# A change to a kernel

A Trainium2 kernel in raw Bass. Each change is traced through the code before it is run; then its result is given, and at the end why.

## The inputs

The reference program's inputs, by name, type and shape:

~~~text
x: float32 [128, 64, 128]
adj: float32 [64, 64]
L0_gnn_W1: float32 [128, 128]
L0_gnn_b1: float32 [128]
L0_gnn_W2: float32 [128, 128]
L0_gnn_b2: float32 [128]
L0_ffn_Wg: float32 [128, 8]
L0_ffn_bg: float32 [8]
L0_ffn_W1: float32 [8, 128, 512]
L0_ffn_b1: float32 [8, 512]
L0_ffn_W2: float32 [8, 512, 128]
L0_ffn_b2: float32 [8, 128]
L1_gnn_Wg0: float32 [128, 128]
L1_gnn_bg0: float32 [128]
L1_gnn_Wg1: float32 [128, 128]
L1_gnn_bg1: float32 [128]
L1_gnn_Wih: float32 [4, 512, 128]
L1_gnn_Whh: float32 [4, 512, 128]
L1_gnn_bih: float32 [4, 512]
L1_gnn_bhh: float32 [4, 512]
L1_ffn_W1: float32 [128, 512]
L1_ffn_b1: float32 [512]
L1_ffn_Wg: float32 [512, 8]
L1_ffn_bg: float32 [8]
L1_ffn_Wd: float32 [8, 512, 128]
L1_ffn_bd: float32 [8, 128]
~~~

## The kernel

This version passes the check below. Parts that the changes do not touch are left out, as marked.

~~~python
from contextlib import ExitStack
import concourse.bass as bass
from concourse import mybir
F32 = mybir.dt.float32
I32 = mybir.dt.int32
BF16 = mybir.dt.bfloat16
ALU = mybir.AluOpType
ACT = mybir.ActivationFunctionType
AX = mybir.AxisListType
ds = bass.ds
P = 128
N = 64
D = 128
B = 128
TILES = B * N // P
GT = 4
GROUPS = TILES // GT
GC = GT * P
# ... lines 19 to 24 left out
FETCHES = GT
# ... lines 26 to 66 left out
def sweep(eng, step, last=GROUPS):
# ... lines 68 to 78 left out
def spectrum(nc, k, sem, A, loads, x_tok):
    with ExitStack() as own:
        def sb(name, shape, dtype=F32):
            return own.enter_context(nc.sbuf_tensor("h_" + name, shape, dtype))
# ... lines 83 to 91 left out
        s2, nrm, rnrm, t, sg, nsg, ic, ntau, xc, yc, ntyc, mc, h2, K = (
            col(n) for n in "s2 nrm rnrm t sg nsg ic ntau xc yc ntyc mc h2 K".split())
# ... lines 94 to 115 left out
        ps, ident, ones, BDU, BDUT, BDAT = k.ps, k.ident, k.ones, k.BDU, k.BDUT, k.BDAT
# ... lines 117 to 128 left out
        def _(sp):
            for h in range(2):
                sp.dma_start(A[:, h * N:(h + 1) * N], loads["adj"]).then_inc(s_adj, 16)
            for q in range(4):
                r = slice(q * TILES // 4, (q + 1) * TILES // 4)
# ... lines 134 to 142 left out
        def _(pool):
            pool.memset(ident[:, :], 0.0).then_inc(s_pool, 1)
            pool.memset(pivot[:, :], 0.0).then_inc(s_pool, 1)
            consts = [pool.memset(ones[:, :], 1.0), pool.memset(BDU[:, :], 0.0), pool.memset(BDUT[:, :], 0.0), pool.memset(BDAT[:, :], 0.0),
# ... lines 147 to 170 left out
        def _(act):
            act.wait_ge(s_turned, 1)
            act.wait_ge(s_const, CONSTS)
            act.activation(BDAT[0:N, 0:N], ps[0][0:N, 0:N], ACT.Copy).then_inc(s_turned_sb, 1)
            act.activation(BDAT[N:P, N:P], ps[0][N:P, 0:N], ACT.Copy).then_inc(s_turned_sb, 1)
            act.wait_ge(s_rowsum, 1)
            act.activation(k.adjsum[:, :].rearrange("p (r t) -> p r t", t=N),
# ... lines 178 to 180 left out
            for i in range(STEPS):
                r = slice(i + 1, N)
# ... lines 183 to 200 left out
            for turn in range(PASSES):
                for c in range(len(LEAVES) - 1):
                    r = slice(LEAVES[c] + (c > 0), LEAVES[c + 1] + 1)
# ... lines 204 to 208 left out
        def _(pe):
# ... lines 210 to 216 left out
            pe.matmul(ps[6][0:1, 0:N], ones[0:N, 0:1], BDAT[0:N, 0:N], start=True, stop=True).then_inc(s_rowsum, 1)
# ... lines 218 to 220 left out
            for i in range(STEPS):
                r = slice(i + 1, N)
# ... lines 223 to 275 left out
        def _(dve):
# ... lines 277 to 303 left out
            for r, o in ((slice(0, N), slice(N, P)), (slice(N, P), slice(0, N))):
# ... lines 305 to 316 left out
            def reflect(i):
                r, rest, at = slice(i + 1, N), slice(i + 2, N), slice(i + 1, i + 2)
# ... lines 319 to 334 left out
                got_h2 = link.put(dot(dve, junk_h[:, r], y[:, r], q[:, r], h2))
                dve.wait_ge(s_scaled, i + 1)
                link.need(got_h2)
                stt(out=x[:, rest], in0=ny[:, rest], scalar=h2, in1=q[:, rest],
                    op0=ALU.mult, op1=ALU.add).then_inc(s_row, 1)
                dve.wait_ge(s_ym, i + 1)
                got_K = link.put(tt_(K, h2, ps[2][:, at], ALU.subtract))
# ... lines 342 to 373 left out
            def counts(turn):
                link(ts_(trial[:, :], k.irow[:, 1:SECT + 1], nwidth, nlo, ALU.mult, ALU.add))
                link(ts_(minors[:, 1, :], trial[:, :], diag2[:, 0:1], None, ALU.add))
                parts = [slice(h * SECT // 2, (h + 1) * SECT // 2) for h in range(2)]
# ... lines 378 to 523 left out
            for r in (slice(0, N), slice(N, P)):
# ... lines 525 to 527 left out
def token_stats(dve, k, g, s_stats):
    for j in range(GT):
        last = dve.bn_stats(k.st6[:, ds(g * GT + j, 1), :].rearrange("p a s -> p (a s)"),
                            k.X[:, ds(g * GT + j, 1), :].rearrange("p a d -> p (a d)"))
# ... lines 532 to 552 left out
def normalize(dve, k, g, u, s_z):
    for j in range(GT):
        last = dve.tensor_scalar(k.ZB[u][:, j * P:(j + 1) * P],
                                 k.X[:, ds(g * GT + j, 1), :].rearrange("p a d -> p (a d)"),
                                 k.mean[:, ds(g * GT + j, 1)], k.rstd[:, ds(g * GT + j, 1)],
                                 ALU.subtract, ALU.mult)
    last.then_inc(s_z, 1)
def group_of(buf, g):
    return buf[:, ds(g * GT, GT), :]
# ... lines 562 to 565 left out
def layer_gnn0(nc, k, sem):
    s_std, s_std_done, s_stats = sem("a_std"), sem("a_std_done"), sem("a_stats")
    z_ready, mixed, mixed_sb = sem("a_z"), sem("a_mixed"), sem("a_mixed_sb")
    up_done, h_ready, dn_done, o_ready, back_done, added = (
        sem("a_up"), sem("a_h"), sem("a_dn"), sem("a_o"), sem("a_back"), sem("a_added"))
    MIX, UP, DN, BACK = [k.ps[0], k.ps[1]], [k.ps[2], k.ps[3]], [k.ps[4], k.ps[5]], [k.ps[6], k.ps[7]]
    with ExitStack() as own:
        O = [own.enter_context(nc.sbuf_tensor(f"a_O{u}", [P, GC], F32)) for u in range(2)]
        HT = [own.enter_context(nc.sbuf_tensor(f"a_H{u}", [P, GC], F32)) for u in range(2)]
        block = own.enter_context(nc.Block())
        @block.vector
        def _(dve):
# ... lines 578 to 580 left out
            normalize(dve, k, 0, 0, z_ready)
            def step(g, u, r):
                first = isinstance(g, int) and g == 0
                v = 1 - u
                if not first:
# ... lines 586 to 588 left out
                    dve.tensor_tensor(O[v][:, :].rearrange("p (t d) -> p t d", d=D),
                                      DN[v][:, :].rearrange("p (t d) -> p t d", d=D),
                                      k.b_g0dn[:, None, :].to_broadcast([P, GT, D]), ALU.add).then_inc(o_ready, 1)
                if not (isinstance(g, int) and g >= GROUPS - 1):
                    if not first:
                        dve.wait_ge(mixed, g)
                    normalize(dve, k, g + 1, v, z_ready)
# ... lines 596 to 603 left out
            dve.wait_ge(added, GROUPS)
            token_stats(dve, k, GROUPS - 1, s_stats)
            dve.wait_ge(s_stats, GROUPS)
        @block.scalar
        def _(act):
            norm_root(act, k, s_std, s_std_done)
            def step(g, u, r):
                if isinstance(g, int) and g == GROUPS:
                    return
                act.wait_ge(mixed, g + 1)
                if not (isinstance(g, int) and g < 2):
                    act.wait_ge(up_done, g - 1)
                act.activation(k.ZS[u][:, :], MIX[u][:, :], ACT.Copy).then_inc(mixed_sb, 1)
# ... lines 617 to 619 left out
                act.activation(HT[u][:, :], UP[u][:, :], ACT.Relu, bias=k.b_g0up[:, :]).then_inc(h_ready, 1)
            sweep(act, step)
        @block.tensor
        def _(pe):
            def step(g, u, r):
                first, end = isinstance(g, int) and g == 0, isinstance(g, int) and g == GROUPS
                v = 1 - u
                if not end:
                    pe.wait_ge(z_ready, g + 1)
                    if not (isinstance(g, int) and g < 2):
                        pe.wait_ge(mixed_sb, g - 1)
                    for j in range(GT):
                        c = slice(j * P, (j + 1) * P)
                        last = pe.matmul(MIX[u][:, c], k.ZB[u][:, c], k.BDU[:, :], start=True, stop=True)
                    last.then_inc(mixed, 1)
                if not first:
                    pe.wait_ge(h_ready, g)
                    if not (isinstance(g, int) and g < 3):
                        pe.wait_ge(o_ready, g - 2)
                    for j in range(GT):
                        c = slice(j * P, (j + 1) * P)
                        last = pe.matmul(DN[v][:, c], HT[v][:, c], k.w_g0[:, 1, :], start=True, stop=True)
                    last.then_inc(dn_done, 1)
                if not end:
                    pe.wait_ge(mixed_sb, g + 1)
                    if not (isinstance(g, int) and g < 2):
                        pe.wait_ge(h_ready, g - 1)
                    pe.matmul(UP[u][:, :], k.w_g0[:, 0, :], k.ZS[u][:, :], start=True, stop=True).then_inc(up_done, 1)
                if not first:
                    pe.wait_ge(o_ready, g)
                    if not (isinstance(g, int) and g < 3):
                        pe.wait_ge(added, g - 2)
                    pe.matmul(BACK[v][:, :], k.BDUT[:, :], O[v][:, :], start=True, stop=True).then_inc(back_done, 1)
# ... lines 653 to 662 left out
def keep_normalized(sp, k, z, z_ready, kept):
    zt = rows_of_tiles(z)
    def step(g, u, r):
        if isinstance(g, int) and g == GROUPS:
            return
        sp.wait_ge(z_ready, g + 1)
        sp.dma_start(group_of(zt, g), k.ZB[u][:, :].rearrange("p (t d) -> p t d", d=D)).then_inc(kept[u], 16)
    sweep(sp, step)
    for u in range(2):
        sp.wait_ge(kept[u], 16 * GROUPS // 2)
def gate0(nc, k, sem, z):
    s_std, s_std_done = sem("b_std"), sem("b_std_done")
    z_ready, turned, turned_sb, logits, logits_sb, s_ex, s_exd = (
# ... lines 676 to 678 left out
    TR, GA = [k.ps[0], k.ps[1]], [k.ps[2], k.ps[3]]
    with ExitStack() as own:
# ... lines 681 to 686 left out
        def _(sp):
            keep_normalized(sp, k, z, z_ready, kept)
        @block.vector
        def _(dve):
# ... lines 691 to 693 left out
            normalize(dve, k, 0, 0, z_ready)
            def step(g, u, r):
                first = isinstance(g, int) and g == 0
                v, before = 1 - u, r - 1 + u
                if not (isinstance(g, int) and g >= GROUPS - 1):
# ... lines 699 to 701 left out
                    normalize(dve, k, g + 1, v, z_ready)
                if not first:
                    dve.wait_ge(logits, g)
                    dve.tensor_tensor(group_of(k.LG, g - 1),
                                      GA[v][:, 0:GT * E].rearrange("p (t e) -> p t e", e=E),
                                      k.b_gate0[:, None, :].to_broadcast([P, GT, E]), ALU.add).then_inc(logits_sb, 1)
            sweep(dve, step)
            dve.wait_ge(logits_sb, GROUPS)
# ... lines 710 to 720 left out
        def _(act):
            norm_root(act, k, s_std, s_std_done)
            def step(g, u, r):
                if isinstance(g, int) and g == GROUPS:
# ... lines 725 to 728 left out
                act.activation(k.ZS[u][:, :], TR[u][:, :], ACT.Copy).then_inc(turned_sb, 1)
# ... lines 730 to 733 left out
        def _(pe):
            def step(g, u, r):
                first, end = isinstance(g, int) and g == 0, isinstance(g, int) and g == GROUPS
                v = 1 - u
                if not end:
                    pe.wait_ge(z_ready, g + 1)
                    if not (isinstance(g, int) and g < 2):
                        pe.wait_ge(turned_sb, g - 1)
                    for j in range(GT):
                        c = slice(j * P, (j + 1) * P)
                        last = pe.transpose(TR[u][:, c], k.ZB[u][:, c], k.ident[:, :])
                    last.then_inc(turned, 1)
                if not first:
# ... lines 747 to 749 left out
                    for j in range(GT):
                        last = pe.matmul(GA[v][:, j * E:(j + 1) * E], k.ZS[v][:, j * P:(j + 1) * P],
# ... lines 752 to 754 left out
def gate1(nc, k, sem, z):
    s_std, s_std_done, z_ready, turned, turned_sb, up, gelu, scores, scores_sb, logits, logits_sb, s_ex, s_exd = (
        sem(f"j_{n}") for n in "std std_done z turned turned_sb up gelu scores scores_sb logits logits_sb ex exd".split())
    kept = [sem(f"j_kept{u}") for u in range(2)]
    TR, UP, SC, GA = k.ps[0:2], k.ps[2:6], k.ps[6], k.ps[7]
    with ExitStack() as own:
        H = [own.enter_context(nc.sbuf_tensor(f"j_H{u}", [P, C, GC], F32)) for u in range(2)]
# ... lines 762 to 766 left out
        def _(sp):
            keep_normalized(sp, k, z, z_ready, kept)
        @block.vector
        def _(dve):
# ... lines 771 to 773 left out
            normalize(dve, k, 0, 0, z_ready)
            def step(g, u, r):
# ... lines 776 to 782 left out
                if not (isinstance(g, int) and g >= GROUPS - 1):
# ... lines 784 to 786 left out
                    normalize(dve, k, g + 1, v, z_ready)
                if not first:
                    dve.wait_ge(logits, g)
                    dve.tensor_tensor(group_of(k.LG, g - 1), GA[:, 0:GT * E].rearrange("p (t e) -> p t e", e=E),
                                      k.b_gate1[:, None, :].to_broadcast([P, GT, E]), ALU.add).then_inc(logits_sb, 1)
            sweep(dve, step)
            dve.wait_ge(logits_sb, GROUPS)
# ... lines 794 to 801 left out
        def _(act):
            norm_root(act, k, s_std, s_std_done)
            def step(g, u, r):
                if isinstance(g, int) and g == GROUPS:
                    return
                act.wait_ge(turned, g + 1)
                if not (isinstance(g, int) and g < 2):
                    act.wait_ge(up, (g - 1) * C)
                act.activation(k.ZS[u][:, :], TR[u][:, :], ACT.Copy).then_inc(turned_sb, 1)
                for c in range(C):
                    act.wait_ge(up, g * C + (c + 1))
                    if c == 0 and not (isinstance(g, int) and g < 2):
                        act.wait_ge(scores, g - 1)
                    act.activation(H[u][:, c, :], UP[c][:, :], ACT.Gelu, bias=k.b_up1[:, c:c + 1]).then_inc(gelu, 1)
# ... lines 816 to 819 left out
        def _(pe):
            def step(g, u, r):
                first, end = isinstance(g, int) and g == 0, isinstance(g, int) and g == GROUPS
                v = 1 - u
                if not end:
                    pe.wait_ge(z_ready, g + 1)
                    if not (isinstance(g, int) and g < 2):
                        pe.wait_ge(turned_sb, g - 1)
                    for j in range(GT):
                        c = slice(j * P, (j + 1) * P)
                        last = pe.transpose(TR[u][:, c], k.ZB[u][:, c], k.ident[:, :])
# ... lines 831 to 838 left out
                if not end:
                    pe.wait_ge(turned_sb, g + 1)
                    for c in range(C):
                        pe.matmul(UP[c][:, :], k.w_up1[:, c * P:(c + 1) * P], k.ZS[u][:, :],
                                  start=True, stop=True).then_inc(up, 1)
                if not first:
# ... lines 845 to 847 left out
                    for j in range(GT):
# ... lines 849 to 852 left out
def route(nc, k, sem, tag, choices, slots):
# ... lines 854 to 860 left out
    with ExitStack() as own:
        def mine(name, shape, dtype=F32):
            return own.enter_context(nc.sbuf_tensor(f"{tag}_{name}", shape, dtype))
# ... lines 864 to 946 left out
def experts(nc, k, sem, tag, z, y, slots, w_up_all, w_up, w_dn, b_up, b_dn):
    w_ready, turned, turned_sb, up, gelu, dn, y_ready, copied = (
        sem(f"{tag}_{n}") for n in "w turned turned_sb up gelu dn y copied".split())
    fetched, stored = ([sem(f"{tag}_{n}{u}") for u in range(2)] for n in ("fetched", "stored"))
    TR, UP, Y = k.ps[0:2], [k.ps[2:4], k.ps[4:6]], k.ps[6:8]
    NT, HALVES = slots // SLOT_TILE, SLOT_TILE // P
    yt = rows_of_tiles(y)
    with ExitStack() as own:
        def mine(name, shape, dtype=F32):
            return [own.enter_context(nc.sbuf_tensor(f"{tag}_{name}{u}", shape, dtype)) for u in range(2)]
        idx = [mine(f"idx{h}_", [P, 1], I32) for h in range(HALVES)]
        Z, ZT, ys = mine("Z", [P, HALVES, P]), mine("ZT", [P, SLOT_TILE]), mine("ys", [P, HALVES, D])
        H = mine("H", [P, C, SLOT_TILE])
# ... lines 960 to 978 left out
        def _(dve):
# ... lines 980 to 986 left out
            def step(t, u, r):
# ... lines 988 to 993 left out
                if not first:
                    v, before = 1 - u, r - 1 + u
                    e = dve.value_load(k.expert[0:1, ds(t - 1, 1)], min_val=0, max_val=E - 1)
                    dve.wait_ge(dn, t)
# ... lines 998 to 1004 left out
        def _(act):
# ... lines 1006 to 1008 left out
            def step(t, u, r):
# ... lines 1010 to 1013 left out
                for c in range(C):
                    if c % 2 == 0:
                        act.wait_ge(up, t * C + (c + 2))
                    if c == 0 and not (isinstance(t, int) and t < 2):
                        act.wait_ge(dn, t - 1)
                    act.activation(H[u][:, c, :], UP[u][c // 2][:, c % 2 * SLOT_TILE:(c % 2 + 1) * SLOT_TILE],
# ... lines 1020 to 1024 left out
        def _(pe):
# ... lines 1026 to 1032 left out
            def step(t, u, r):
# ... lines 1034 to 1037 left out
                if not end:
# ... lines 1039 to 1043 left out
                    for c in range(C):
                        pe.matmul(UP[u][c // 2][:, c % 2 * SLOT_TILE:(c % 2 + 1) * SLOT_TILE],
                                  (w1[u] if w_up is not None else w_up_all)[:, c * P:(c + 1) * P], ZT[u][:, :],
                                  start=True, stop=True).then_inc(up, 1)
                if not (isinstance(t, int) and t >= NT - 1):
                    turn(t + 1, v, r + u)
                if not first:
# ... lines 1051 to 1059 left out
                    last.then_inc(dn, 1)
# ... lines 1061 to 1081 left out
def combine1(nc, k, sem, y, out_tok):
# ... lines 1083 to 1085 left out
    with ExitStack() as own:
        Y = [[own.enter_context(nc.sbuf_tensor(f"v_Y{u}{f}", [P, D], F32)) for f in range(2)] for u in range(FETCHES)]
# ... lines 1088 to 1106 left out
                sp.dma_start(out_tok[:, ds(s * 2, 2), :], k.X[:, ds(s * 2, 2), :]).then_inc(s_out, 16)
            sp.wait_ge(s_out, 16 * STEPS_)
def inverse_root(dve, link, k, v, out, bits, half, t):
    link(dve.tensor_scalar(bits.bitcast(I32), v.bitcast(I32), 1, None, ALU.logical_shift_right))
    link.put(dve.tensor_scalar(half, v, -0.5, None, ALU.mult))
    link(dve.tensor_scalar(out.bitcast(I32), bits.bitcast(I32), -1.0, SEED, ALU.mult, ALU.add))
    for _ in range(3):
        link(dve.tensor_tensor(t, out, half, ALU.mult))
        link(dve.tensor_tensor(t, t, out, ALU.mult))
        link(dve.scalar_tensor_tensor(out=out, in0=t, scalar=1.5, in1=out, op0=ALU.add, op1=ALU.mult))
def gnn1(nc, k, sem, y):
    (scaled, z_ready, mixed, mixed_sb, up, h_ready, dn, o_ready, mix2, h2, used, fed, gated, cell, tanh_c, hid) = (
        sem("d_" + n) for n in
        "scaled z mixed mixed_sb up h dn o mix2 h2 used fed gated cell tanhc hid".split())
    fetched = [sem(f"d_fetched{b}") for b in range(AHEAD)]
    MIX, UP, DN, MIX2, GATE = [k.ps[0], k.ps[7]], k.ps[1], k.ps[2], k.ps[3], k.ps[4:7]
    USED = [0, 2, 3]
    with ExitStack() as own:
        def pair(name):
            return [own.enter_context(nc.sbuf_tensor(f"d_{name}{u}", [P, GC], F32)) for u in range(2)]
        Y = [[own.enter_context(nc.sbuf_tensor(f"d_Y{b}{f}", [P, D], F32)) for f in range(2)] for b in range(AHEAD)]
        O, HT, HS, gi, gg, go, cs, tcs = (pair(n) for n in "O H HS gi gg go cs tc".split())
        gates = {0: gi, 2: gg, 3: go}
        bits, half, root = (own.enter_context(nc.sbuf_tensor(f"d_{n}", [P, GT], F32)) for n in ("bits", "half", "root"))
        block = own.enter_context(nc.Block())
        @block.gpsimd
        def _(pool):
            for n in range(TILES):
                b = n % AHEAD
                if n >= AHEAD:
                    pool.wait_ge(used, n + 1 - AHEAD)
                for f in range(2):
                    pool.indirect_dma_start(Y[b][f][:, :], None, y,
                                            bass.IndirectOffsetOnAxis(ap=k.seat[f][:, n:n + 1], axis=0)
                                            ).then_inc(fetched[b], 16)
        @block.vector
        def _(dve):
            link = Chain(dve, k.ch)
            tt_, ts_, stt = dve.tensor_tensor, dve.tensor_scalar, dve.scalar_tensor_tensor
            def combine(n):
                b = n % AHEAD
                dve.wait_ge(fetched[b], 32 * (n // AHEAD + 1))
                link(stt(out=k.X[:, n, :], in0=Y[b][0][:, :], scalar=k.W1[:, n:n + 1], in1=k.X[:, n, :],
                         op0=ALU.mult, op1=ALU.add))
                stt(out=k.X[:, n, :], in0=Y[b][1][:, :], scalar=k.W2[:, n:n + 1], in1=k.X[:, n, :],
                    op0=ALU.mult, op1=ALU.add).then_inc(used, 1)
            def stats(n):
                dve.wait_ge(used, n + 1)
                link.put(dve.bn_stats(k.st6[:, n, :], k.X[:, n, :]))
            def scale(g):
                r = slice(g * GT, (g + 1) * GT)
                me, ve, mo, vo = (k.st6[:, r, n] for n in (1, 2, 4, 5))
                link.need(link.n)
                got_even = link.put(tt_(k.ga[:, :], me, mo, ALU.subtract))
                got_both = link.put(tt_(k.gb[:, :], ve, vo, ALU.add))
                link.put(tt_(k.gm[:, :], me, mo, ALU.add))
                link.need(got_both)
                got_sum = link.put(ts_(k.gb[:, :], k.gb[:, :], 1.0 / D, EPS, ALU.mult, ALU.add))
                link.need(got_even)
                link(tt_(k.ga[:, :], k.ga[:, :], k.ga[:, :], ALU.mult))
                link.need(got_sum)
                link(stt(out=k.ga[:, :], in0=k.ga[:, :], scalar=0.25, in1=k.gb[:, :], op0=ALU.mult, op1=ALU.add))
                inverse_root(dve, link, k, k.ga[:, :], k.rstd[:, r], bits[:, :], half[:, :], root[:, :])
                stt(out=k.mean[:, r], in0=k.gm[:, :], scalar=-0.5, in1=k.rstd[:, r],
                    op0=ALU.mult, op1=ALU.mult).then_inc(scaled, 1)
            def add_bias(g):
                u = g % 2
                dve.wait_ge(dn, g + 1)
                if g >= 2:
                    dve.wait_ge(mix2, g - 1)
                tt_(O[u][:, :].rearrange("p (t d) -> p t d", d=D), DN[:, :].rearrange("p (t d) -> p t d", d=D),
                    k.b_g1b[:, None, :].to_broadcast([P, GT, D]), ALU.add).then_inc(o_ready, 1)
            def new_cell(g):
                u = g % 2
                dve.wait_ge(gated, g + 1)
                if g >= 2:
                    dve.wait_ge(tanh_c, g - 1)
                tt_(cs[u][:, :], gi[u][:, :], gg[u][:, :], ALU.mult).then_inc(cell, 1)
            def new_state(g):
                u = g % 2
                dve.wait_ge(tanh_c, g + 1)
                tt_(sequences(k.BIG, g).rearrange("h t b -> h b t"), go[u][:, :].rearrange("h (b t) -> h b t", t=N),
                    tcs[u][:, :].rearrange("h (b t) -> h b t", t=N), ALU.mult).then_inc(hid, 1)
            for g in range(GROUPS + 2):
                for j in range(GT):
# ... lines 1192 to 1204 stand in the diff
            dve.wait_ge(hid, GROUPS)
        @block.scalar
        def _(act):
            def normalized(g):
                u = g % 2
                act.wait_ge(scaled, g + 1)
                if g >= 2:
                    act.wait_ge(mixed, g - 1)
                for j in range(GT):
                    n = g * GT + j
                    last = act.activation(k.ZB[u][:, j * P:(j + 1) * P], k.X[:, n, :], ACT.Identity,
                                          bias=k.mean[:, n:n + 1], scale=k.rstd[:, n:n + 1])
                last.then_inc(z_ready, 1)
            def gate(g):
                u = g % 2
                act.wait_ge(fed, g + 1)
                if g >= 2:
                    act.wait_ge(hid, g - 1)
                for n, j in enumerate(USED):
# ... lines 1224 to 1256 stand in the diff
                        pe.wait_ge(gated, g - 1)
# ... lines 1258 to 1291 stand in the diff
    return wide, lanes, nw // wide * (B // lanes)
def lstm(nc, k, sem):
    fed, gated, cell, tanh_c, hid = sem("e_fed"), sem("e_gated"), sem("e_cell"), sem("e_tanhc"), sem("e_hid")
    with ExitStack() as own:
        def own_sb(name):
            return [own.enter_context(nc.sbuf_tensor(f"e_{name}{u}", [P, GC], F32)) for u in range(2)]
        gi, gf, gg, go, cs, tcs, hs = (own_sb(n) for n in ("gi", "gf", "gg", "go", "cs", "tc", "hs"))
        tmp = own_sb("tmp")
        gates = [gi, gf, gg, go]
        block = own.enter_context(nc.Block())
        def plan():
            base = 0
            for p in range(2, SKIPS + 1):
                wide, lanes, groups = windows(p)
                yield p, wide, lanes, groups // 2, base
                base += groups * p
        def view(buf, wide, lanes):
            return buf[:, 0:wide * lanes].rearrange("h (w b) -> h w b", b=lanes)
        def state(i, u, s, p, wide, lanes):
            span = k.BIG[:, 0:N // p * p * B].rearrange("h (w s b) -> h w s b", s=p, b=B)
            if lanes == B:
                return span[:, ds((i * 2 + u) * wide, wide), s, :]
            return span[:, ds(i * wide, wide), s, u * lanes:(u + 1) * lanes]
        @block.tensor
        def _(pe):
            for p, wide, lanes, pairs, base in plan():
                with pe.Fori(0, pairs) as i:
                    for s in range(p):
                        for u in range(2):
                            n = i * (2 * p) + (base + 2 * s + u)
                            pe.wait_ge(gated, n + 1)
                            used = [0, 2, 3] if s == 0 else [0, 1, 2, 3]
                            for j in used:
                                w = (p - 1) * GATES + j
                                o = view(k.ps[4 * u + j], wide, lanes)
                                last = pe.matmul(o, k.w_ihT[:, w, :], state(i, u, s, p, wide, lanes),
                                                 start=True, stop=(s == 0))
                            if s:
                                pe.wait_ge(hid, n + 1)
                                for j in used:
                                    w = (p - 1) * GATES + j
                                    last = pe.matmul(view(k.ps[4 * u + j], wide, lanes), k.w_hhT[:, w, :],
                                                     view(hs[u], wide, lanes), start=False, stop=True)
                            last.then_inc(fed, 1)
        @block.scalar
        def _(act):
            act.sem_inc(gated, 2)
            for p, wide, lanes, pairs, base in plan():
                with act.Fori(0, pairs) as i:
                    for s in range(p):
                        for u in range(2):
                            n = i * (2 * p) + (base + 2 * s + u)
                            act.wait_ge(fed, n + 1)
                            act.wait_ge(hid, n + 1)
                            for j in ([0, 2, 3] if s == 0 else [0, 1, 2, 3]):
                                w = (p - 1) * GATES + j
                                last = act.activation(gates[j][u][:, 0:wide * lanes], k.ps[4 * u + j][:, 0:wide * lanes],
                                                      ACT.Tanh if j == 2 else ACT.Sigmoid,
                                                      bias=k.b_lstm[:, w:w + 1])
                            last.then_inc(gated, 1)
                        for u in range(2):
                            n = i * (2 * p) + (base + 2 * s + u)
                            act.wait_ge(cell, n + 1)
                            act.activation(tcs[u][:, 0:wide * lanes], cs[u][:, 0:wide * lanes], ACT.Tanh).then_inc(tanh_c, 1)
        @block.vector
        def _(dve):
            dve.sem_inc(hid, 2)
            link = Chain(dve, k.ch)
            for p, wide, lanes, pairs, base in plan():
                w = wide * lanes
                with dve.Fori(0, pairs) as i:
                    for s in range(p):
                        for u in range(2):
                            n = i * (2 * p) + (base + 2 * s + u)
                            dve.wait_ge(gated, n + 3)
                            if s == 0:
                                dve.tensor_tensor(cs[u][:, 0:w], gi[u][:, 0:w], gg[u][:, 0:w], ALU.mult).then_inc(cell, 1)
                            else:
                                link(dve.tensor_tensor(tmp[u][:, 0:w], gi[u][:, 0:w], gg[u][:, 0:w], ALU.mult))
                                link(dve.tensor_tensor(cs[u][:, 0:w], gf[u][:, 0:w], cs[u][:, 0:w], ALU.mult))
                                dve.tensor_tensor(cs[u][:, 0:w], cs[u][:, 0:w], tmp[u][:, 0:w], ALU.add).then_inc(cell, 1)
                        for u in range(2):
                            n = i * (2 * p) + (base + 2 * s + u)
                            dve.wait_ge(tanh_c, n + 1)
                            if s < p - 1:
                                dve.tensor_tensor(hs[u][:, 0:w], go[u][:, 0:w], tcs[u][:, 0:w], ALU.mult).then_inc(hid, 1)
                            else:
                                dve.tensor_tensor(state(i, u, p - 1, p, wide, lanes), view(go[u], wide, lanes),
                                                  view(tcs[u], wide, lanes), ALU.mult).then_inc(hid, 1)
# ... lines 1381 to 1383 left out
def add_back(nc, k, sem):
    copied, turned, added, s_stats = sem("f_copied"), sem("f_turned"), sem("f_added"), sem("f_stats")
    with nc.Block() as block:
        @block.scalar
        def _(act):
            def step(g, u, r):
                if isinstance(g, int) and g == GROUPS:
# ... lines 1391 to 1393 left out
                act.activation(k.ZS[u][:, :].rearrange("h (b t) -> h b t", t=N),
# ... lines 1395 to 1397 left out
        def _(pe):
            def step(g, u, r):
                if isinstance(g, int) and g == GROUPS:
# ... lines 1401 to 1404 left out
                for j in range(GT):
                    c = slice(j * P, (j + 1) * P)
                    last = pe.transpose(k.ps[u][:, c], k.ZS[u][:, c], k.ident[:, :])
# ... lines 1408 to 1410 left out
        def _(dve):
            def step(g, u, r):
                if isinstance(g, int) and g == GROUPS:
# ... lines 1414 to 1421 left out
            dve.wait_ge(added, GROUPS)
            token_stats(dve, k, GROUPS - 1, s_stats)
            dve.wait_ge(s_stats, GROUPS)
def gnn_ffn_kernel(nc, x, adj, g0_W1, g0_b1, g0_W2, g0_b2, f0_Wg, f0_bg, f0_W1, f0_b1, f0_W2, f0_b2,
# ... lines 1426 to 1428 left out
    with ExitStack() as ctx:
        def sb(name, shape, dtype=F32):
            return ctx.enter_context(nc.sbuf_tensor(name, shape, dtype))
        def sem(name):
            return ctx.enter_context(nc.semaphore(name))
# ... lines 1434 to 1439 left out
        k.w_g1 = sb("w_g1", [P, 2, D])
# ... lines 1441 to 1457 left out
        k.b_g1a = sb("b_g1a", [1, D])
# ... lines 1459 to 1464 left out
        k.BDAT = sb("BDAT", [P, P])
        k.adjsum = sb("adjsum", [1, GC])
        k.ga, k.gb, k.gm, k.gs = (sb(n, [P, GT]) for n in ("ga", "gb", "gm", "gs"))
# ... lines 1468 to 1479 left out
        k.ZB = [sb(f"ZB{u}", [P, GC]) for u in range(2)]
        k.ZS = [sb(f"ZS{u}", [P, GC]) for u in range(2)]
# ... lines 1482 to 1486 left out
        rest = [(k.w_g0[:, 0, :], g0_W1), (k.w_g0[:, 1, :], g0_W2), (k.b_g0dn[:, :], everywhere(g0_b2)),
                (k.w_gate0[:, :], f0_Wg), (k.b_gate0[:, :], everywhere(f0_bg)),
                (k.w_up0[:, :, :], up0),
                (k.w_g1[:, 0, :], g1_W0), (k.w_g1[:, 1, :], g1_W1),
                (k.b_g1a[:, :], g1_b0.rearrange("(o d) -> o d", o=1)), (k.b_g1b[:, :], everywhere(g1_b1)),
# ... lines 1492 to 1550 left out
~~~

## The check

Each version is built for the chip and then run in the instruction-level simulator with its race detector on. The run must end, and the outputs must be finite and agree with the reference within bounds. A version can fail by a data race, a semaphore race, a deadlock, NaN or inf, wrong values, a read of memory that it has not written, or a refusal by the build. The simulator fills memory that was never written with NaN and refuses most reads of bytes that still belong to an earlier tile.

## Change 1, to the kernel above

~~~diff
--- before.py
+++ after.py
@@ -1192,13 +1192,12 @@
                     if g < GROUPS:
                         combine(g * GT + j)
                         stats(g * GT + j)
+                    if j == 0 and g >= 2:
+                        new_cell(g - 2)
                     if j == 1 and g >= 2:
-                        new_cell(g - 2)
-                    if j == 2:
-                        if g >= 2:
-                            new_state(g - 2)
-                        if 1 <= g <= GROUPS:
-                            add_bias(g - 1)
+                        new_state(g - 2)
+                    if j == 2 and 1 <= g <= GROUPS:
+                        add_bias(g - 1)
                 if g < GROUPS:
                     scale(g)
             link.reset()
@@ -1224,33 +1223,57 @@
                     last = act.activation(gates[j][u][:, :], GATE[n][:, :], ACT.Tanh if j == 2 else ACT.Sigmoid,
                                           bias=k.b_lstm[:, j:j + 1])
                 last.then_inc(gated, 1)
-            for g in range(GROUPS + 2):
+            normalized(0)
+            for g in range(GROUPS + 1):
                 u = g % 2
-                if g < GROUPS:
-                    normalized(g)
-                if 1 <= g <= GROUPS:
-                    gate(g - 1)
                 if g < GROUPS:
                     act.wait_ge(mixed, g + 1)
                     if g >= 2:
                         act.wait_ge(up, g - 1)
                     act.activation(k.ZS[u][:, :], MIX[u][:, :], ACT.Copy).then_inc(mixed_sb, 1)
-                if 1 <= g <= GROUPS:
-                    act.wait_ge(cell, g)
-                    act.activation(tcs[1 - u][:, :], cs[1 - u][:, :], ACT.Tanh).then_inc(tanh_c, 1)
+                if g >= 1:
+                    act.wait_ge(mix2, g)
+                    if g >= 3:
+                        act.wait_ge(fed, g - 2)
+                    act.activation(HS[1 - u][:, :], MIX2[:, :], ACT.Relu).then_inc(h2, 1)
                 if g < GROUPS:
                     act.wait_ge(up, g + 1)
                     if g >= 2:
                         act.wait_ge(dn, g - 1)
                     act.activation(HT[u][:, :], UP[:, :], ACT.Relu).then_inc(h_ready, 1)
-                    act.wait_ge(mix2, g + 1)
-                    if g >= 2:
-                        act.wait_ge(fed, g - 1)
-                    act.activation(HS[u][:, :], MIX2[:, :], ACT.Relu).then_inc(h2, 1)
+                if g >= 1:
+                    gate(g - 1)
+                if g < GROUPS - 1:
+                    normalized(g + 1)
+                if g >= 1:
+                    act.wait_ge(cell, g)
+                    act.activation(tcs[1 - u][:, :], cs[1 - u][:, :], ACT.Tanh).then_inc(tanh_c, 1)
         @block.tensor
         def _(pe):
             for g in range(GROUPS + 1):
                 u = g % 2
+                if g < GROUPS:
+                    pe.wait_ge(z_ready, g + 1)
+                    if g >= 2:
+                        pe.wait_ge(mixed_sb, g - 1)
+                    for j in range(GT):
+                        c = slice(j * P, (j + 1) * P)
+                        last = pe.matmul(MIX[u][:, c], k.ZB[u][:, c], k.BDAT[:, :], start=True, stop=True)
+                    last.then_inc(mixed, 1)
+                if g >= 1:
+                    pe.wait_ge(o_ready, g)
+                    if g >= 2:
+                        pe.wait_ge(h2, g - 1)
+                    for j in range(GT):
+                        c = slice(j * P, (j + 1) * P)
+                        last = pe.matmul(MIX2[:, c], O[1 - u][:, c], k.BDAT[:, :], start=True, stop=True)
+                    last.then_inc(mix2, 1)
+                if g < GROUPS:
+                    pe.wait_ge(mixed_sb, g + 1)
+                    if g >= 1:
+                        pe.wait_ge(h_ready, g)
+                    pe.matmul(UP[:, :], k.w_g1[:, 0, :], k.ZS[u][:, :], start=True, stop=False)
+                    pe.matmul(UP[:, :], k.b_g1a[:, :], k.adjsum[:, :], start=False, stop=True).then_inc(up, 1)
                 if g >= 1:
                     pe.wait_ge(h2, g)
                     if g >= 2:
@@ -1258,34 +1281,14 @@
                     for n, j in enumerate(USED):
                         last = pe.matmul(GATE[n][:, :], k.w_ihT[:, j, :], HS[1 - u][:, :], start=True, stop=True)
                     last.then_inc(fed, 1)
-                if g == GROUPS:
-                    break
-                pe.wait_ge(z_ready, g + 1)
-                if g >= 2:
-                    pe.wait_ge(mixed_sb, g - 1)
-                for j in range(GT):
-                    c = slice(j * P, (j + 1) * P)
-                    last = pe.matmul(MIX[u][:, c], k.ZB[u][:, c], k.BDAT[:, :], start=True, stop=True)
-                last.then_inc(mixed, 1)
-                pe.wait_ge(mixed_sb, g + 1)
-                if g >= 1:
-                    pe.wait_ge(h_ready, g)
-                pe.matmul(UP[:, :], k.w_g1[:, 0, :], k.ZS[u][:, :], start=True, stop=False)
-                pe.matmul(UP[:, :], k.b_g1a[:, :], k.adjsum[:, :], start=False, stop=True).then_inc(up, 1)
-                pe.wait_ge(h_ready, g + 1)
-                if g >= 1:
-                    pe.wait_ge(o_ready, g)
-                for j in range(GT):
-                    c = slice(j * P, (j + 1) * P)
-                    last = pe.matmul(DN[:, c], HT[u][:, c], k.w_g1[:, 1, :], start=True, stop=True)
-                last.then_inc(dn, 1)
-                pe.wait_ge(o_ready, g + 1)
-                if g >= 1:
-                    pe.wait_ge(h2, g)
-                for j in range(GT):
-                    c = slice(j * P, (j + 1) * P)
-                    last = pe.matmul(MIX2[:, c], O[u][:, c], k.BDAT[:, :], start=True, stop=True)
-                last.then_inc(mix2, 1)
+                if g < GROUPS:
+                    pe.wait_ge(h_ready, g + 1)
+                    if g >= 1:
+                        pe.wait_ge(o_ready, g)
+                    for j in range(GT):
+                        c = slice(j * P, (j + 1) * P)
+                        last = pe.matmul(DN[:, c], HT[u][:, c], k.w_g1[:, 1, :], start=True, stop=True)
+                    last.then_inc(dn, 1)
 def windows(n_skip):
     nw = N // n_skip
     wide, lanes = {2: (4, B), 3: (7, B // 2), 4: (4, B)}[n_skip]
~~~

### Trace

1. Hunks, in the diff's order (GROUPS = 16, GT = 4).
 - DVE loop of `gnn1`: `new_cell(g - 2)` moves from j == 1 to j == 0, `new_state(g - 2)` from j == 2 to j == 1; `add_bias(g - 1)` stays at j == 2. Semaphores gated, tanh_c, cell, hid, dn, mix2, o_ready; buffers cs, BIG, O, DN (bank 2).
 - ACT loop: `normalized(0)` is hoisted, and the trip runs over `range(GROUPS + 1)`. Order in a trip: ZS copy, HS of g-1, HT, `gate(g - 1)`, `normalized(g + 1)`, tanh of g-1. Buffers ZB, ZS, HS, HT, tcs; banks 0, 7, 1, 3 and 4 to 6.
 - PE loop: order in a trip becomes MIX of g, MIX2 of g-1, UP of g, GATE of g-1, DN of g. Banks 0/7, 3, 1, 4 to 6, 2.

2. DVE order by hand. For g = 0: four combines and stats, then `scale(0)`, which ends in `.then_inc(scaled, 1)`, so scaled = 1. For g = 1: combines, at j = 2 `add_bias(0)` with `dve.wait_ge(dn, g + 1)`, i.e. dn >= 1, then `scale(1)`, scaled = 2. For g = 2: j = 0 `new_cell(0)` waits gated >= 1; j = 1 `new_state(0)` waits tanh_c >= 1; j = 2 `add_bias(1)` waits dn >= 2; only after the j loop does `scale(2)` make scaled = 3.

3. ACT and PE, trip 0. ACT's `normalized(0)` needs scaled >= 1, which DVE supplies without waiting on either engine; z_ready = 1. PE issues MIX[0], mixed = 1, then waits mixed_sb >= 1. ACT copies ZS[0], mixed_sb = 1, and waits up >= 1. PE issues UP, up = 1, and waits h_ready >= 1. ACT writes HT[0], h_ready = 1, skips `gate`, and reaches `normalized(1)`, which needs scaled >= 2. PE issues DN, dn = 1. DVE's `add_bias(0)` opens, o_ready = 1, and `scale(1)` gives scaled = 2. ACT then sets z_ready = 2. The first trip flows.

4. Trip 1. PE: z_ready >= 2 holds, mixed = 2; `pe.wait_ge(o_ready, g)` with 1 holds, mix2 = 1; it waits mixed_sb >= 2. ACT: mixed >= 2, mixed_sb = 2; `act.wait_ge(mix2, g)` with 1 holds, HS[0] written, h2 = 1; it waits up >= 2. PE: h_ready >= 1 holds, up = 2; h2 >= 1 holds, GATE issued, fed = 1; it waits h_ready >= 2. ACT: HT[1], h_ready = 2; `gate(0)` with `act.wait_ge(fed, g + 1)`, fed >= 1, holds, so gated = 1. PE: DN, dn = 2, and it goes on to z_ready >= 3.

5. Question: can ACT finish trip 1? Next in its order is `if g < GROUPS - 1: normalized(g + 1)`, with g = 1, so `normalized(2)`, whose first line `act.wait_ge(scaled, g + 1)` asks scaled >= 3. The tanh that follows, `act.wait_ge(cell, g)` and `.then_inc(tanh_c, 1)`, stands behind it in ACT's own stream; a sequencer wait that does not open holds what comes after it there, since ScalarE's queue is strict FIFO as the Trainium skill's PSUM page states.

6. Follow scaled = 3 on DVE. In g = 2, `new_cell(0)` opens on gated = 1 and sets cell = 1. Then at j = 1 `combine(9)` and `stats(9)` run, and `new_state(0)` executes `dve.wait_ge(tanh_c, g + 1)`, tanh_c >= 1. The only increment of tanh_c is the ACT tanh of step 5, which has never been issued: tanh_c = 0. `scale(2)`, the only source of the third scaled increment, is behind this wait in the DVE stream (VectorE is also strict FIFO). So ACT waits for scaled = 3 from DVE, and DVE waits for tanh_c = 1 from ACT. Nothing else increments either: `scaled` is touched in `scale` only, and there is no `sem_inc` in `gnn1`, unlike the seeds in `lstm`.

7. Is the old order free of this ring? Before, ACT's trip 1 held `normalized(1)`, `gate(0)` and the tanh of cell 0, and `normalized(2)` came in trip 2. The tanh thus preceded the wait on scaled >= 3, while DVE's `new_state(0)` before `scale(2)` was already there. The hoist of `normalized(g + 1)` ahead of the tanh is what closes the ring, not the shift of `new_state` from j == 2 to j == 1, since either position precedes `scale(2)`.

8. Could the Pool side hold things earlier? `pool.wait_ge(used, n + 1 - AHEAD)` depends on combines only. AHEAD is in an unseen line, but if it were tiny the combines still supply `used` in order. The gather never waits on ACT, so it neither breaks nor relieves the ring.

9. The other places, briefly. MIX2 in bank 3: PE overwrites it in trip 2 after `pe.wait_ge(h2, g - 1)`, h2 >= 1, the ACT read of HS for group 0. UP in bank 1: `pe.wait_ge(h_ready, g)` precedes each overwrite. DN in bank 2: `pe.wait_ge(o_ready, g)` precedes each overwrite, the DVE read being the incrementer. HS[0] is rewritten at g = 3 after `act.wait_ge(fed, g - 2)`, fed >= 1, the GATE matmuls of group 0. HT[0] is rewritten at g = 2 after dn >= 1. ZB[0] in `normalized(2)` is guarded by mixed >= 1. The data guards are in place.

10. Last trips do not matter: PE stands at z_ready >= 3, ACT at scaled >= 3, DVE at tanh_c >= 1, all before trip 2 does any work.

11. Weighing: no race is met in trips 0 and 1, and every operand is the one used before. The ring of steps 5 and 6 rests on program order within two engines and fixed semaphore values, so it holds on every schedule. The forecast is a deadlock in `gnn1` at group 2.

Verdict before the run: it deadlocks (chance of passing: 2 in 100).

### Result

The version deadlocked.

~~~text
DeadlockException: Deadlock detected!
simulate(): machine quiescent with 17 timeline(s) still parked — deadlock:
  core 0 I-7445: parked on SemWait { wait: SyncWait { sync_type: semaphore, id: 153, ant_name: Some("d_used"), wait_mode: sem_ge_imm, wait_value: Some(11), wait_reg: None }, receive_overhead_ns: 8 }
  core 0 I-7904: parked on SemWait { wait: SyncWait { sync_type: semaphore, id: 157, ant_name: Some("d_tanhc"), wait_mode: sem_ge_imm, wait_value: Some(1), wait_reg: None }, receive_overhead_ns: 7 }
  core 0 I-8881: parked on SemWait { wait: SyncWait { sync_type: semaphore, id: 143, ant_name: Some("d_scaled"), wait_mode: sem_ge_imm, wait_value: Some(3), wait_reg: None }, receive_overhead_ns: 4 }
[cut]
~~~

## Trying a fix

Steps 5 to 7 found it: `d_scaled` 3 parks `normalized(2)` and `d_tanhc` 1 parks `new_state(0)`; `d_used` 11 follows from ten combines. The list is cut. The repair must issue the tanh before `normalized(g + 1)`, keeping both new pipelines.

~~~diff
--- before.py
+++ after.py
@@ -1244,9 +1244,9 @@
                 if g >= 1:
                     gate(g - 1)
-                if g < GROUPS - 1:
-                    normalized(g + 1)
                 if g >= 1:
                     act.wait_ge(cell, g)
                     act.activation(tcs[1 - u][:, :], cs[1 - u][:, :], ACT.Tanh).then_inc(tanh_c, 1)
+                if g < GROUPS - 1:
+                    normalized(g + 1)
         @block.tensor
         def _(pe):
~~~

In ACT trip g, `gate(g - 1)` supplies gated = g, DVE's `new_cell(g - 1)` supplies cell = g, and the tanh opens `new_state(g - 1)`. DN of g needs only HT of g, already written, so `add_bias(g)` and `scale(g + 1)` follow and release `normalized(g + 1)`. The `hid` wait in `gate` still precedes the rewrite of `tcs`. The last trips drain likewise. The main remaining risk is a hidden race through left-out lines, which appears small. Chance of passing: 93 in 100.

The patched version passed the check.

The run confirms that the ring is open and that no other fault stops this version; it was not run on a chip. It cures the fault and drops no wait. It gives up the early `normalized(g + 1)`, now behind the tanh's `cell` wait.

"must issue the tanh before" is false: `new_state(g - 2)` after `scale(g)` also opens the ring (not run). "needs only HT of g" is false: DN also has `pe.wait_ge(o_ready, g)`.

## Why change 1 failed

The rule that decides the case is in the code: each engine meets its waits in its written order, and the Trainium skill's PSUM page calls the ScalarE and VectorE queues strict FIFO.

What protected these lines before the change was ACT's tanh of group 0, written ahead of `normalized(2)`.

A chip would hang too (not run): the Trainium skill's debugging page lists unsatisfiable semaphore waits as a cause of hangs.

The trace in hindsight. The forecast was right, and by the true cause. Steps 5 and 6 decided it.

Step 9 is false in "the ACT read of HS for group 0": the instruction that increments `h2` reads `MIX2` and writes `HS`. Its conclusion about bank 3 stands.

Step 10 is false in "all before trip 2 does any work": DVE had already run `combine(8)`, `new_cell(0)` and `combine(9)` of its g = 2.

Step 8 left AHEAD open; the result shows Pool waiting on a combine behind DVE, a consequence of the ring. PE's stand at z_ready >= 3 is not in the printed part of the message; it follows from the code.

To carry over. When a change moves a wait on one engine ahead of an increment that another engine awaits, walk both streams with real semaphore values and check that the moved wait's producer does not stand behind the wait for that increment.
